# A change to a kernel

A Trainium2 kernel in raw Bass. Each change is traced through the code before it is run; then its result is given, and at the end why.

## The inputs

From the reference program:

~~~python
kernel_name = 'mk_adaln_ffn_d1_seqx_r4_ede8f9'
_drawn_inputs = setup_inputs
def setup_inputs(seed: int=0):
    np.random.seed(seed)
    _w = jnp.asarray
    def _rec_inputs():
        import jax
        import jax.numpy as jnp
        _rk = jax.random.key(seed)
        x = -0.000125 + 0.9999 * jax.random.normal(jax.random.fold_in(_rk, 1), (32, 256, 256), jnp.float32)
        _lenS = 256 - jax.random.randint(jax.random.fold_in(_rk, 7), (32,), 0, max(1, 256 // 4) + 1, jnp.int32)
        _lenS2 = 256 - jax.random.randint(jax.random.fold_in(_rk, 8), (32,), 0, max(1, 256 // 4) + 1, jnp.int32)
        cond_1024 = 0.00513981 + 1.0024 * jax.random.normal(jax.random.fold_in(_rk, 11), (32, 256), jnp.float32)
        return (x, cond_1024)
    x, cond_1024 = _rec_inputs()
    def _L0_cond_setup():
        import jax, jax.numpy as jnp
        import numpy as np
        IN_FEATURES = 256
        OUT_FEATURES = 256
        BATCH = 32
        SEQ = 256
        EPS = 1e-08
        key = jax.random.key(seed)
        k1, k2, k3 = jax.random.split(key, 3)
        Efou = jax.random.normal(k1, (BATCH, SEQ, IN_FEATURES), dtype=jnp.float32)
        y = jax.random.normal(k2, (BATCH, IN_FEATURES), dtype=jnp.float32)
        weight = jax.random.normal(k3, (IN_FEATURES, OUT_FEATURES), dtype=jnp.float32)
        return {'Efou': Efou, 'y': y, 'weight': weight}
    _L0_cond_all = _L0_cond_setup()
    _L0_cond_in = {k: v for k, v in _L0_cond_all.items() if k in ('weight',)}
    del _L0_cond_all
    def _L0_ffn_setup():
        import jax, jax.numpy as jnp
        import numpy as np
        B, S, D = (4, 512, 256)
        EXP = 4
        H = EXP * D
        E = 8
        TOP_K = 2
        key = jax.random.key(seed)
        ks = jax.random.split(key, 8)
        scale1 = 1.0 / np.sqrt(D)
        scale2 = 1.0 / np.sqrt(H)
        x = jax.random.normal(ks[0], (B, S, D), dtype=jnp.float32)
        W1 = jax.random.uniform(ks[1], (E, D, H), jnp.float32, -scale1, scale1)
        b1 = jax.random.uniform(ks[2], (E, H), jnp.float32, -scale1, scale1)
        W2 = jax.random.uniform(ks[3], (E, H, D), jnp.float32, -scale2, scale2)
        b2 = jax.random.uniform(ks[4], (E, D), jnp.float32, -scale2, scale2)
        Wr = jax.random.uniform(ks[5], (D, E), jnp.float32, -scale1, scale1)
        br = jax.random.uniform(ks[6], (E,), jnp.float32, -scale1, scale1)
        return {'input_emb': x, 'W1': W1, 'b1': b1, 'W2': W2, 'b2': b2, 'Wr': Wr, 'br': br}
    _L0_ffn_all = _L0_ffn_setup()
    _L0_ffn_in = {k: v for k, v in _L0_ffn_all.items() if k in ('W1', 'b1', 'W2', 'b2', 'Wr', 'br')}
    del _L0_ffn_all
    return {'x': x, 'cond_1024': cond_1024, 'L0_cond_weight': _L0_cond_in['weight'], 'L0_ffn_W1': _L0_ffn_in['W1'], 'L0_ffn_b1': _L0_ffn_in['b1'], 'L0_ffn_W2': _L0_ffn_in['W2'], 'L0_ffn_b2': _L0_ffn_in['b2'], 'L0_ffn_Wr': _L0_ffn_in['Wr'], 'L0_ffn_br': _L0_ffn_in['br']}
def setup_inputs(seed=0):
    import zlib
    import numpy as np
    out = dict(_drawn_inputs(seed))
    spreads = {}
    factors = {'L0_ffn_b1': 5.447, 'L0_ffn_b2': 4.419}
    for name, (base, spread) in spreads.items():
        noise = np.random.default_rng([zlib.crc32(name.encode()), seed]).standard_normal(out[name].shape)
        drawn = base * np.exp(spread * noise) if base else spread * noise
        out[name] = jnp.asarray(drawn.astype(out[name].dtype))
    for name, factor in factors.items():
        out[name] = (out[name] * factor).astype(out[name].dtype)
    return out
~~~

## The kernel

This version passes the check below. Parts that the changes do not touch are left out, as marked.

~~~python
import concourse.bass as bass
from concourse import mybir
from contextlib import ExitStack
def bass_adaln_moe_ffn(
    nc: bass.Bass,
    x: bass.AP,
    xT: bass.AP,
    condT: bass.AP,
    w: bass.AP,
    wT: bass.AP,
    wr: bass.AP,
    br: bass.AP,
# ... lines 13 to 17 left out
):
# ... lines 19 to 26 left out
    P = 128
    T, D = x.shape
    DC = D // P
    B = condT.shape[2]
    S = T // B
    ST = S // P
    NT = T // P
    E = br.shape[0]
    HC = b1.shape[2]
    NQ = experts.shape[1]
# ... lines 37 to 39 left out
    TOPK = 2
# ... lines 41 to 45 left out
    ZW = D + E
# ... lines 47 to 51 left out
    U = 8
    XG = 2
# ... lines 54 to 59 stand in the diff
    N_PICK = 17
    FAR = -3.0e38
    NOWHERE = 1024.0
    JW = 2 * E * 2
    TG = P // JW
    NTG = NT // TG
    HG = NTG // 2
    BG = 512 // P
    NSEG = 2 * E
    NJ1 = T // 2 // TB
# ... lines 70 to 83 stand in the diff
    d_rows = nc.dram_tensor("d_rows", (B, ZW), f32, kind="Internal").ap()
    ctx = ExitStack()
    with ctx:
        def sb(name, shape, dt, stack=ctx):
            return stack.enter_context(nc.sbuf_tensor(name, shape, dt))
        def sem(name):
            return ctx.enter_context(nc.semaphore(name))
# ... lines 91 to 100 left out
        b2_all = sb("b2_all", [P, E, D], f32)
        ident = sb("ident", [P, P], f32)
# ... lines 103 to 114 stand in the diff
        r_next = sb("r_next", [P, Q], f32)
        r_cur = sb("r_cur", [P, Q], f32)
        cond_sb = sb("cond_sb", [P, DC, B], f32)
        ys = sb("ys", [P, DC, B], f32)
# ... lines 119 to 127 left out
        logit = sb("logit", [P, HT, E], f32)
        expo = sb("expo", [P, HT, E], f32)
# ... lines 130 to 138 left out
        before = sb("before", [P, P], bf16)
        ones_bf = sb("ones_bf", [P, P], bf16)
        ident_bf = sb("ident_bf", [P, P], bf16)
        ones = sb("ones", [P, NSEG], f32)
# ... lines 143 to 147 left out
        col_i = sb("col_i", [P, E, NT], i32)
        mine = sb("mine", [P, TOPK, HT, E], f32)
# ... lines 150 to 156 stand in the diff
        full_e = sb("full_e", [P, E], f32)
        full_q = sb("full_q", [P, E], f32)
# ... lines 159 to 167 left out
        row_no = sb("row_no", [P, 1], f32)
        iota_row = sb("iota_row", [P, P], bf16)
        iota_col = sb("iota_col", [P, NSC], f32)
        weight_j = sb("weight_j", [P, NTG], f32)
# ... lines 172 to 174 left out
        partial = sb("partial", [P, NTG * P], bf16)
# ... lines 176 to 182 left out
        y_other = sb("y_other", [P, Q, D], f32, work)
        past_late = sb("past_late", [P, MAXB + 1, NSEG], f32, work)
        work.close()
# ... lines 186 to 195 stand in the diff
        w_m = [sb(f"w_m{u}", [P, 2, DC, ZW], f32r, stage_a) for u in range(2)]
        stage_a.close()
        stage_b = ExitStack()
        w_hi += [sb(f"w_hi{k}", [P, QW], f32r, stage_b) for k in range(NQ // 2, NQ)]
        w_lo += [sb(f"w_lo{k}", [P, QW], f32r, stage_b) for k in range(NQ // 2, NQ)]
        h = [sb(f"h{i}", [P, TB], f32, stage_b) for i in range(NHP)]
        h_hi = [sb(f"h_hi{i}", [P, TB], f32r, stage_b) for i in range(NHX)]
        h_lo = [sb(f"h_lo{i}", [P, TB], f32r, stage_b) for i in range(NHX)]
        z_hi = sb("z_hi", [P, DC, TB], f32r, stage_b)
# ... lines 205 to 218 stand in the diff
        psum = ctx.enter_context(nc.psum_tensor("psum", [P, 8, 512], f32))
        bank = [psum[:, i, :] for i in range(8)]
# ... lines 221 to 226 stand in the diff
        col_ps, table_ps = side[:, 0:NTG], side[:, NTG:NTG + NSC]
        pick_ps = bank[3].rearrange("p (k n e) -> p k n e", k=4, e=E)
# ... lines 229 to 232 left out
        part_ps = [bank[0], bank[1], side, side]
# ... lines 234 to 249 left out
        s_drep = [sem(f"s_drep{g}") for g in range(NG)]
        s_w = sem("s_w")
        s_x = [sem(f"s_x{g}") for g in range(U // XG)]
        s_xs = sem("s_xs")
        s_xhi = sem("s_xhi")
        s_xlo = sem("s_xlo")
# ... lines 256 to 261 stand in the diff
        s_chosen = sem("s_chosen")
        s_zst = [sem(f"s_zst{g}") for g in range(NG)]
# ... lines 264 to 267 left out
        s_place = sem("s_place")
# ... lines 269 to 273 left out
        s_hot = sem("s_hot")
        s_hot2 = sem("s_hot2")
        s_colhot = sem("s_colhot")
        s_negrow = sem("s_negrow")
# ... lines 278 to 285 stand in the diff
        s_tab = sem("s_tab")
        s_dec = sem("s_dec")
# ... lines 288 to 291 left out
        s_raw = [sem(f"s_raw{k}") for k in range(NQ)]
# ... lines 293 to 296 left out
        s_get = sem("s_get")
# ... lines 298 to 307 left out
        s_hhi = sem("s_hhi")
        s_hlo = sem("s_hlo")
# ... lines 310 to 315 stand in the diff
        N_BLOCKS = 5
        def back(c):
# ... lines 318 to 321 left out
            eng.wait_ge(s_blocks, N_BLOCKS)
            return eng.value_load(n_blocks[0:1, 0:1], min_val=NB_MIN, max_val=MAXB)
# ... lines 324 to 337 stand in the diff
            return z_row[b % 2] if is_early(b) else z_row[0]
# ... lines 339 to 357 left out
        def _(sp):
            sp.dma_start(cond_sb[:], condT).then_inc(s_in, 16)
            sp.dma_start(w_sb[:], w.rearrange("(c p) o -> p c o", p=P)).then_inc(s_in, 16)
            sp.dma_start(wT_sb[:], wT.rearrange("(c p) i -> p c i", p=P)).then_inc(s_in, 16)
            sp.dma_start(wr_sb[:], wr.rearrange("(c p) e -> p c e", p=P)).then_inc(s_in, 16)
            for g in range(U // XG):
                sp.dma_start(x_buf[:, g], xT[:, :, g * XG * S:(g + 1) * XG * S]).then_inc(s_x[g], 16)
            def copy_x(i):
                rows = T // INIT
                sp.dma_start(out[ds(i * rows, rows), :], x[ds(i * rows, rows), :]).then_inc(s_init, 16)
            def store_z(g):
                sp.wait_ge(s_pick, (g + 1) * N_PICK)
                sp.dma_start(z_rows[ds(g * GT * P, GT * P), :].rearrange("(n p) z -> p n z", p=P),
                             z_of_group[g]).then_inc(s_zst[g], 16)
            def load_weights(e, k):
                sp.dma_start(raw[k][:], experts[e, k]).then_inc(s_raw[k], 16)
            def load_x(i, g):
                sp.wait_ge(s_xs, ((i - 1) * U + (g + 1) * XG) * DC)
                sp.dma_start(x_buf[:, g], xT[:, :, ds((i * U + g * XG) * S, XG * S)]).then_inc(s_x[g], 16)
            copy_x(0)
            sp.dma_start(br_rep[:], br.rearrange("(a e) -> a e", a=1).to_broadcast([P, E])).then_inc(s_bias, 16)
            sp.dma_start(weight_j[:], slot_weight).then_inc(s_bias, 16)
            sp.wait_ge(s_drow, 2)
            sp.dma_start(d_rows, d_sb[:]).then_inc(s_dst, 16)
            sp.wait_ge(s_dst, 16)
            def load_d(i):
                if i >= 2:
                    sp.wait_ge(s_z, (i - 1) * U)
                sp.dma_start(d_rep[:, i % 2].rearrange("p b z -> p (b z)"),
                             d_rows[i * U:(i + 1) * U, :].rearrange("(a b) z -> a (b z)", a=1)
                             .to_broadcast([P, U * ZW])).then_inc(s_drep[i], 16)
# ... lines 389 to 393 left out
            load_x(2, 1)
# ... lines 395 to 412 stand in the diff
                copy_x(i)
            sp.wait_ge(s_get, 2 * 16 * Q)
            for i in range(EARLY_COPIES, INIT):
                sp.wait_ge(s_init, i * 16)
                copy_x(i)
            sp.wait_ge(s_early, N_EARLY)
            for g in range(1, NSEG):
                if g == E + 1:
                    sp.wait_ge(s_blocks, N_BLOCKS)
                b = sp.value_load(blocks_to[0:1, g - 1:g], min_val=0, max_val=MAXB)
                for k in range(NQ):
                    sp.wait_ge(s_raw[k], g * 16)
                    sp.wait_ge(s_wlo, b * NQ + k + 1)
                    load_weights(g % E, k)
            sp.wait_ge(s_init, INIT * 16)
        @block.gpsimd
        def _(pool):
# ... lines 430 to 433 left out
            pool.memset(ones[:], 1.0).then_inc(s_const, 1)
# ... lines 435 to 449 left out
            pool.iota(iota_row[:], pattern=[[1, P]], base=0, channel_multiplier=0, **exact).then_inc(s_const, 1)
            pool.iota(iota_col[:], pattern=[[1, NSC]], base=0, channel_multiplier=0, **exact).then_inc(s_const, 1)
            pool.iota(row_no[:], pattern=[[0, 1]], base=1, channel_multiplier=1, **exact).then_inc(s_const, 1)
# ... lines 453 to 457 left out
            for q in range(Q):
                pool.dma_start(out[T + q * P:T + (q + 1) * P, :], zero[:, 0:D]).then_inc(s_put, 16)
            def x_lo_of(b):
                pool.wait_ge(s_xhi, b + 1)
                pool.tensor_tensor(out=x_lo[b % NX][:], in0=x_s[b % NS][:], in1=x_hi[b % NX][:].bitcast(f32),
                                   op=ALU.subtract).then_inc(s_xlo, 1)
            def router_columns(b):
# ... lines 465 to 483 stand in the diff
                        out=row_of(b)[:, q, :], out_offset=None, in_=rows,
                        in_offset=bass.IndirectOffsetOnAxis(ap=index[:, b * Q + q:b * Q + q + 1], axis=0)
                    ).then_inc(s_get, 16)
            def rows_written():
                for g in range(2, NG):
                    pool.wait_ge(s_zst[g], 16)
# ... lines 490 to 503 left out
            def put_early(b):
                for q in range(Q):
                    pool.indirect_dma_start(
                        out=out, out_offset=bass.IndirectOffsetOnAxis(ap=idx_early[:, b * Q + q:b * Q + q + 1], axis=0),
                        in_=y_at(b)[:, q, :], in_offset=None, compute_op=ALU.add).then_inc(s_put, 16)
            def scatter_add(b):
# ... lines 510 to 512 left out
                for q in range(Q):
                    pool.indirect_dma_start(
                        out=out, out_offset=bass.IndirectOffsetOnAxis(ap=idx_put[:, q:q + 1], axis=0),
                        in_=y[0][:, q, :], in_offset=None, compute_op=ALU.add).then_inc(s_put, 16)
# ... lines 517 to 547 left out
            last = last_of(pool)
# ... lines 549 to 552 left out
            pool.wait_ge(s_put, (last + 2) * (16 * Q))
        @block.scalar
        def _(act):
            act.wait_ge(s_v, 1)
            act.activation(root[:], v[:], ACT.Sqrt).then_inc(s_root, 1)
            act.activation(exp_tables[:], v[:, 0, 0:1], ACT.Exp).then_inc(s_tables, 1)
            def x_s_of(b):
                if b % XG == 0:
                    act.wait_ge(s_x[b % U // XG], (b // U + 1) * 16)
                for c in range(DC):
                    act.activation(x_s[b % NS][:, c, :],
                                   x_buf[:, b % U // XG, c, (b % XG) * S:(b % XG + 1) * S],
                                   ACT.Copy, scale=ys[:, c, b:b + 1]).then_inc(s_xs, 1)
            def x_hi_of(b):
# ... lines 567 to 573 stand in the diff
                if b > NX:
# ... lines 575 to 586 stand in the diff
                for t in range(half * TG // 2, (half + 1) * TG // 2):
                    for k in range(TOPK):
                        act.activation(away[:, t, k, :], iota_row[:], ACT.Abs,
# ... lines 590 to 599 stand in the diff
                act.activation(hot[:, k, :, 1], hot[:, k, :, 0], ACT.Copy, scale=row_no[:, 0:1]).then_inc(s_hot2, 1)
            def partial_of(g):
                act.wait_ge(s_part, (g // BG + 1) * BG)
                act.activation(partial[:, g * P:(g + 1) * P], part_ps[g // BG][:, (g % BG) * P:(g % BG + 1) * P],
                               ACT.Copy, scale=weight_j[:, g:g + 1]).then_inc(s_psb, 1)
            def col_of_of(r, o, a):
                act.wait_ge(s_column, 2 * r + o + 1)
# ... lines 607 to 630 stand in the diff
                    act.wait_ge(s_h2, (b - 1) * HC + (k + 1) * CQ)
                act.activation(w_hi[k][:], raw[k][:], ACT.Copy).then_inc(s_whi, 1)
            def z_hi_of(b, fresh):
# ... lines 634 to 636 left out
                for c in range(DC):
                    act.activation(z_hi[:, c, :], zt_ps[c][:, 0:TB], ACT.Copy).then_inc(s_zhi, 1)
            def second_half(b, c):
                if (b, c) == (0, 7):
                    act.wait_ge(s_latepick, 3)
                    act.activation(expo[:], logit[:], ACT.Exp).then_inc(s_exp, 1)
                if (b, c) == (3, 6):
                    act.wait_ge(s_latepick, N_PICK)
                    for g in range(2, NG):
# ... lines 646 to 671 stand in the diff
                    partial_of(g + 1)
                if b == 8 and c in (6, 7):
                    col_of_of(1, 0, c - 6)
# ... lines 675 to 677 left out
            def block_of_act(b, fresh):
# ... lines 679 to 682 left out
                for c in range(HC):
# ... lines 684 to 686 left out
                    if act_hi(b, c):
                        act.wait_ge(s_h2, b * HC + c + 1 - NHX)
                        act.activation(h_hi[c % NHX][:], h_ps[c % HP][:, 0:TB], ACT.Relu,
                                       bias=b1_all[:, ds(e, 1), c]).then_inc(s_hhi_act, 1)
                    act.activation(h[c % NHP][:], h_ps[c % HP][:, 0:TB], ACT.Relu,
                                   bias=b1_all[:, ds(e, 1), c]).then_inc(s_relu, 1)
                    if c == 0:
                        weights_hi(b, 2, seg, fresh)
                    if c == 1:
                        act.wait_ge(s_rcur, b + 1)
                        for q in range(Q):
                            act.activation(b2_r[:, q, :], b2_all[:, ds(e, 1), :].rearrange("p a d -> p (a d)"),
                                           ACT.Copy, scale=r_cur[:, q:q + 1]).then_inc(s_b2r, 1)
# ... lines 700 to 720 left out
        def _(dve):
# ... lines 722 to 728 left out
            dve.tensor_tensor(out=ys2[:], in0=ys[:], in1=ys[:], op=ALU.mult).then_inc(s_ys, 1)
            dve.tensor_tensor(out=w2_sb[:], in0=w_sb[:], in1=w_sb[:], op=ALU.mult).then_inc(s_ys, 1)
            for c in range(DC):
                for u in range(2):
                    dve.tensor_copy(w_m[u][:, 0, c, 0:D], w_sb[:, c, :]).then_inc(s_w, 1)
            dve.wait_ge(s_w, 2 * DC)
            for c in range(DC):
                for u in range(2):
                    dve.tensor_tensor(out=w_m[u][:, 1, c, 0:D], in0=w_sb[:, c, :],
                                      in1=w_m[u][:, 0, c, 0:D].bitcast(f32), op=ALU.subtract).then_inc(s_w, 1)
# ... lines 739 to 746 left out
            dve.tensor_tensor(out=dwr[:], in0=dT[:].unsqueeze(3).to_broadcast([P, DC, B, E]),
                              in1=wr_sb[:].unsqueeze(2).to_broadcast([P, DC, B, E]), op=ALU.mult).then_inc(s_d, 1)
            dve.wait_ge(s_dr, 1)
            dve.wait_ge(s_const, N_CONST)
            for c in range(DC):
# ... lines 752 to 772 stand in the diff
                    width, tiles, zs = GT, slice(g * GT, (g + 1) * GT), z_of_group[g]
                    tie, rest, prefer_g = tie_ps, rest_ps, prefer_ps
                    counted, base = s_pick, g * N_PICK
# ... lines 776 to 780 left out
                scores = zs[:, :, D:ZW]
                first_g, second_g = picks[:, 0, tiles, :], picks[:, 1, tiles, :]
                chosen_g = chosen[:, :, tiles].rearrange("p e n -> p n e")
                prefer_all = prefer[:].unsqueeze(1).to_broadcast([P, width, E])
# ... lines 785 to 791 stand in the diff
                    bias = bias_ps if g < 2 else br_rep[:].unsqueeze(1).to_broadcast([P, width, E])
                    ins = dve.tensor_tensor(out=rest, in0=scores, in1=bias, op=ALU.add)
# ... lines 794 to 820 left out
                if n == 13:
                    dve.tensor_tensor(out=chosen_g, in0=tie, in1=first_g, op=ALU.add).then_inc(s_chosen, 1)
# ... lines 823 to 835 left out
            def last(s):
                dve.wait_ge(s, done[s.name])
# ... lines 838 to 842 left out
            def position(n, r):
                half = slice(r * HT, (r + 1) * HT)
                rank_sum = rank_late[:] if r else rank_sum_ps
                over = over_late[:] if r else over_ps
# ... lines 847 to 866 left out
                if n == 7:
                    signal(dve.tensor_reduce(place[:], mine[:], AX.X, ALU.add), s_place)
                if n == 8:
                    dve.tensor_scalar(over[:, 0], place[:], float(P), None, ALU.is_ge).then_inc(s_place, 1)
                    signal(dve.tensor_scalar(over[:, 1], place[:], float(P), None, ALU.is_lt), s_place)
# ... lines 872 to 884 stand in the diff
                    if r:
                        dve.wait_ge(s_part, HG)
                    o = 11 - n
                    dve.tensor_tensor(out=hot[:, :, :, 0, :, o], in0=picks[:, :, half, :],
                                      in1=over[:, 1 - o].unsqueeze(3).to_broadcast([P, TOPK, HT, E]),
                                      op=ALU.mult).then_inc(s_hot, 1)
                if n == 12:
                    signal(dve.tensor_single_scalar(col_i[:, :, half], ahead_i[:], P.bit_length() - 1,
                                                    op=ALU.logical_shift_right), s_place)
# ... lines 894 to 901 stand in the diff
                                  in1=(row[:] if r else row_ps)[:, :, t:t + TG].unsqueeze(3).to_broadcast([P, TOPK, TG, P]),
                                  op=ALU.is_equal).then_inc(s_rowhot, 1)
            def full_blocks():
# ... lines 905 to 911 left out
                dve.tensor_scalar(full_q[:], full_e[:], float(Q), None, ALU.mult).then_inc(s_dec, 1)
# ... lines 913 to 940 left out
            def early_column(o):
                last(s_block)
                dve.scalar_tensor_tensor(out=column[o][:, :, 0:HT], in0=column[o][:, :, 0:HT], scalar=NOWHERE,
                                         in1=at_first[:, :, 0:HT], op0=ALU.mult, op1=ALU.add).then_inc(s_column, 1)
            def late_jump(o):
                last(s_block)
                signal(dve.tensor_tensor(out=column[o][:], in0=column[o][:], in1=by_expert(jump[:], NT), op=ALU.mult), s_block)
            def late_column(o):
                last(s_block)
# ... lines 950 to 993 stand in the diff
                              in1=col_j[:, 0:HG].unsqueeze(2).to_broadcast([P, HG, NSC1]),
                              op=ALU.is_equal).then_inc(s_colhot, 1)
            dve.wait_ge(s_tab, 1)
            dve.tensor_scalar(idx_early[:], table_ps[:, 0:NSC1], -1.0, None, ALU.add).then_inc(s_idx_early, 1)
# ... lines 998 to 1161 left out
        def _(pe):
# ... lines 1163 to 1174 left out
            for ic in range(DC):
                for c in range(DC):
# ... lines 1177 to 1182 stand in the diff
                if b == 1:
                    pe.wait_ge(s_drow, 2)
                if b >= NZ:
                    pe.wait_ge(s_z, b - NZ + 1)
# ... lines 1187 to 1193 stand in the diff
                                        stop=(c == DC - 1))
                ins.then_inc(s_zps, 1)
            def ranks(r):
                half = chosen[:, :, r * HT:(r + 1) * HT]
                pe.wait_ge(s_chosen, r + 2)
# ... lines 1199 to 1216 stand in the diff
                for t in range(TG):
                    for k in range(TOPK):
                        ins = pe.matmul(part_ps[g // BG][t * JW:(t + 1) * JW, (g % BG) * P:(g % BG + 1) * P],
                                        hot[:, k, (g - r * HG) * TG + t].rearrange("p s e o -> p (s e o)"),
                                        rows[:, t, k, :], start=(k == 0), stop=(k == TOPK - 1))
                ins.then_inc(s_part, 1)
# ... lines 1223 to 1229 left out
            def table(r):
                groups, width = (NTG, NSC) if r else (HG, NSC1)
                pe.wait_ge(s_colhot, 1 + 4 * r)
                for g in range(groups):
                    pe.wait_ge(s_psb, g + 1)
# ... lines 1235 to 1246 stand in the diff
                if (b, c) == (7, 6):
                    pe.wait_ge(s_hot2, 2 * TOPK)
                    for g in range(HG, HG + BG):
# ... lines 1250 to 1253 left out
                if (b, c) == (9, 6):
                    pe.wait_ge(s_psb, NTG)
# ... lines 1256 to 1271 left out
            def first_product(b, c, fresh):
                if c % CQ == 0:
                    pe.wait_ge(s_wlo, (b + 1) * NQ + c // CQ + 1)
# ... lines 1275 to 1296 left out
            def block_of_pe(b, fresh):
                for c in range(HC):
# ... lines 1299 to 1302 left out
                        second_product(b, c - LAG, fresh)
                    if is_early(b):
# ... lines 1305 to 1310 stand in the diff
            n = blocks_of(pe)
            with pe.Fori(N1, n) as b:
                block_of_pe(b, False)
def kernel(**inputs):
# ... lines 1315 to 1318 left out
    P = 128
# ... lines 1320 to 1322 left out
    B, S, D = x.shape
    w = a["L0_cond_weight"]
    W1, W2 = a["L0_ffn_W1"], a["L0_ffn_W2"]
    E, _, H = W1.shape
    HC, DC, NQ = H // P, D // P, 4
# ... lines 1328 to 1342 left out
    JW = 4 * E
# ... lines 1344 to 1354 left out
~~~

## The check

Each version is built for the chip and then run in the instruction-level simulator with its race detector on. The run must end, and the outputs must be finite and agree with the reference within bounds. A version can fail by a data race, a semaphore race, a deadlock, NaN or inf, wrong values, a read of memory that it has not written, or a refusal by the build. The simulator fills memory that was never written with NaN and refuses most reads of bytes that still belong to an earlier tile.

## Change 1, to the kernel above

~~~diff
--- before.py
+++ after.py
@@ -54,6 +54,7 @@
     NS = 4
     NX = 4
     NZ = 3
+    NW = 4
     GT = U * ST
     NG = NT // GT
     HT = NT // 2
@@ -70,14 +71,14 @@
     N1 = -(-(TOPK * T // 2 - E * (TB - 1)) // TB)
     NSC1 = N1 * Q
     NB_MIN = -(-TOPK * T // TB)
-    HOT = 4
-    AHOT = 3
-    EARLY_ACT = (2, 5)
-    EARLY_POOL = (3,)
     ACT_HI = (3, 6, 7)
     LATE_ACT = (8, 9, 12)
-    EARLY_DVE = tuple(g for g in range(HG) if g not in EARLY_ACT + EARLY_POOL)
     LATE_DVE = tuple(g for g in range(HG, NTG) if g not in LATE_ACT)
+    HB = B // 2
+    AT_RANK = HB + 2
+    AT_COLUMN = HB + 7
+    AT_PARTS = (HB + 10, HB + 12)
+    AT_TABLE = HB + 13
     INIT = 8
     EARLY_COPIES = 3
     z_rows = nc.dram_tensor("z_rows", (T + TB, ZW), f32, kind="Internal").ap()
@@ -103,12 +104,15 @@
         ident_r = sb("ident_r", [P, P], f32r)
         zero = sb("zero", [P, ZW], f32)
         start = ExitStack()
-        w_sb = sb("w_sb", [P, DC, D], f32, start)
         wT_sb = sb("wT_sb", [P, DC, D], f32, start)
         w2_sb = sb("w2_sb", [P, DC, D], f32, start)
         dwr = sb("dwr", [P, DC, B, E], f32, start)
+        w_sb = sb("w_sb", [P, DC, D], f32, start)
         start.close()
         raw = [sb(f"raw{k}", [P, QW], f32) for k in range(NQ)]
+        early = ExitStack()
+        early_row_hot = [sb(f"early_row_hot{g}", [P, TG, TOPK, P], bf16, early) for g in range(HG)]
+        early.close()
         w_hi = [sb(f"w_hi{k}", [P, QW], f32r) for k in range(NQ // 2)]
         w_lo = [sb(f"w_lo{k}", [P, QW], f32r) for k in range(NQ // 2)]
         z_row = [sb(f"z_row{i}", [P, Q, ZW], f32) for i in range(2)]
@@ -150,7 +154,6 @@
         place = sb("place", [P, TOPK, HT], f32)
         neg_row = sb("neg_row", [P, TOPK, HT], f32)
         row = sb("row", [P, TOPK, HT], bf16)
-        row_f = sb("row_f", [P, TOPK, HT], f32)
         more = sb("more", [P, E, NJ], f32)
         count_e = sb("count_e", [P, E], f32)
         nb_e = sb("nb_e", [P, E], f32)
@@ -186,10 +189,12 @@
         z_once = sb("z_once", [P, GT, ZW], f32)
         z_of_group = (z_all[:, GT:2 * GT, :], z_once[:], z_all[:, 0:GT, :], z_all[:, GT:2 * GT, :])
         stage_a = ExitStack()
-        m_all = sb("m_all", [P, 2, DC, B * E], f32r, stage_a)
+        m_all = sb("m_all", [P, 2, DC, HB * E], f32r, stage_a)
+        m_f32 = sb("m_f32", [P, DC, HB, E], f32, stage_a)
         d_sb = sb("d_sb", [B, ZW], f32, stage_a)
         d_rep = sb("d_rep", [P, 2, U, ZW], f32, stage_a)
         x_buf = sb("x_buf", [P, U // XG, DC, XG * S], f32, stage_a)
+        w_f = [sb(f"w_f{u}", [P, DC, ZW], f32, stage_a) for u in range(NW)]
         x_s = [sb(f"x_s{u}", [P, DC, S], f32, stage_a) for u in range(NS)]
         x_hi = [sb(f"x_hi{u}", [P, DC, S], f32r, stage_a) for u in range(NX)]
         x_lo = [sb(f"x_lo{u}", [P, DC, S], f32r, stage_a) for u in range(NX)]
@@ -205,14 +210,12 @@
         z_lo = sb("z_lo", [P, DC, TB], f32r, stage_b)
         y = [sb("y0", [P, Q, D], f32, stage_b), y_other]
         b2_r = sb("b2_r", [P, Q, D], f32, stage_b)
+        row_hot = [sb(f"row_hot{g}", [P, TG, TOPK, P], bf16, stage_b) for g in range(HG)]
+        away = sb("away", [P, TG, TOPK, P], bf16, stage_b)
         hot = sb("hot", [P, TOPK, HT, 2, E, 2], bf16, stage_b)
         column = [sb(f"column{o}", [P, E, NT], f32, stage_b) for o in range(2)]
         at_first = sb("at_first", [P, E, NT], f32, stage_b)
         col_of = sb("col_of", [P, NT, 2, E, 2], bf16, stage_b)
-        row_hot = [sb(f"row_hot{g}", [P, TG, TOPK, P], bf16, stage_b) for g in range(HOT)]
-        row_hot3 = [sb(f"row_hot3_{g}", [P, TG, TOPK, P], bf16, stage_b) for g in range(len(EARLY_POOL))]
-        row_hot2 = [sb(f"row_hot2_{g}", [P, TG, TOPK, P], bf16, stage_b) for g in range(AHOT)]
-        away = sb("away", [P, TG, TOPK, P], bf16, stage_b)
         col_hot_early = sb("col_hot_early", [P, HG, NSC1], bf16, stage_b)
         past = sb("past", [P, N1, E], f32, stage_b)
         stage_b.close()
@@ -221,6 +224,8 @@
         d_ps, dr_ps = bank[0], bank[1]
         m_ps = [bank[2 + c] for c in range(DC)]
         z_ps = [psum[:, (4 + ST * u) % 8:(4 + ST * u) % 8 + ST, 0:ZW] for u in range(NZ)]
+        def z_at(b):
+            return z_ps[b % NZ if b < HB else (b + 1) % 2]
         side = bank[2]
         rank_ps = side[:, 0:E * HT].rearrange("p (e n) -> p e n", e=E)
         total_ps = side[:, E * HT:2 * E * HT].rearrange("p (e n) -> p e n", e=E)
@@ -256,6 +261,9 @@
         s_wm = sem("s_wm")
         s_zps = sem("s_zps")
         s_z = sem("s_z")
+        s_wf = sem("s_wf")
+        s_mf32 = sem("s_mf32")
+        s_zcopy = sem("s_zcopy")
         s_pickc = sem("s_pickc")
         s_pick = sem("s_pick")
         s_exp = sem("s_exp")
@@ -278,8 +286,6 @@
         s_away = sem("s_away")
         s_rowhot = sem("s_rowhot")
         s_rowhot2 = sem("s_rowhot2")
-        s_rowf = sem("s_rowf")
-        s_rowhot3 = sem("s_rowhot3")
         s_expert_bias = sem("s_expert_bias")
         s_part = sem("s_part")
         s_psb = sem("s_psb")
@@ -310,6 +316,7 @@
         s_h2 = sem("s_h2")
         s_y = sem("s_y")
         N_CONST = 20
+        N_FOLD = 2
         N_INPUTS = 4
         N_BIAS = 2
         N_EARLY = 2
@@ -324,14 +331,9 @@
         def last_of(eng):
             return eng.value_load(n_blocks[0:1, 1:2], min_val=NB_MIN - 1, max_val=MAXB - 1)
         def row_hot_at(g):
-            if g in LATE_DVE:
-                n = LATE_DVE.index(g)
-                return row_hot[n][:] if n < HOT else row_hot3[n - HOT][:]
-            if g in EARLY_DVE:
-                return row_hot[EARLY_DVE.index(g) % HOT][:]
-            if g in EARLY_POOL:
-                return row_hot3[EARLY_POOL.index(g)][:]
-            return row_hot2[(EARLY_ACT + LATE_ACT).index(g) % AHOT][:]
+            if g < HG:
+                return early_row_hot[g][:]
+            return row_hot[(LATE_DVE + LATE_ACT).index(g)][:]
         def is_early(b):
             return isinstance(b, int) and b < N1
         def row_of(b):
@@ -395,18 +397,20 @@
             load_d(2)
             load_x(2, 2)
             load_x(2, 3)
+            load_d(3)
+            store_z(0)
             load_x(3, 0)
             load_x(3, 1)
-            load_d(3)
-            store_z(0)
+            store_z(1)
             load_x(3, 2)
             load_x(3, 3)
-            store_z(1)
-            for k in range(NQ):
-                load_weights(0, k)
+            load_weights(0, 0)
             sp.dma_start(b1_all[:], b1).then_inc(s_expert_bias, 16)
             sp.dma_start(b2_all[:].rearrange("p e d -> p (e d)"),
                          b2.rearrange("(a e) d -> a (e d)", a=1).to_broadcast([P, E * D])).then_inc(s_expert_bias, 16)
+            sp.wait_ge(s_wf, HB * N_FOLD)
+            for k in range(1, NQ):
+                load_weights(0, k)
             for q in range(Q):
                 sp.dma_start(z_rows[T + q * P:T + (q + 1) * P, :], zero[:]).then_inc(s_spare, 16)
             for i in range(1, EARLY_COPIES):
@@ -465,19 +469,23 @@
                 if b >= 2:
                     pool.wait_ge(s_zps, b - 1)
                 pool.tensor_copy(w_m[b % 2][:, :, :, D:ZW], m_all[:, :, :, b * E:(b + 1) * E]).then_inc(s_wm, 1)
-            for b in range(B):
+            def folded_weights(b):
+                if b >= HB + NW:
+                    pool.wait_ge(s_zps, b - NW + 1)
+                if b % U == 0:
+                    pool.wait_ge(s_drep[b // U], 16)
+                pool.tensor_tensor(out=w_f[b % NW][:, :, 0:D], in0=w_sb[:],
+                                   in1=d_rep[:, b // U % 2, b % U:b % U + 1, 0:D].to_broadcast([P, DC, D]),
+                                   op=ALU.mult).then_inc(s_wf, 1)
+                pool.tensor_copy(w_f[b % NW][:, :, D:ZW], m_f32[:, :, b - HB, :]).then_inc(s_wf, 1)
+            for b in range(HB):
                 x_lo_of(b)
                 if b == 0:
                     pool.wait_ge(s_w, 6 * DC)
                 router_columns(b)
-            for n, g in enumerate(EARLY_POOL):
-                pool.wait_ge(s_zps, B)
-                pool.wait_ge(s_rowf, 1)
-                for t in range(TG):
-                    for k in range(TOPK):
-                        ins = pool.tensor_scalar(row_hot3[n][:, t, k, :], iota_row[:],
-                                                 row_f[:, k, g * TG + t:g * TG + t + 1], None, ALU.is_equal)
-                ins.then_inc(s_rowhot3, 1)
+            pool.wait_ge(s_mf32, DC)
+            for b in range(HB, B):
+                folded_weights(b)
             def fetch(b, index, rows):
                 for q in range(Q):
                     pool.indirect_dma_start(
@@ -567,7 +575,16 @@
                 act.wait_ge(s_xs, (b + 1) * DC)
                 act.activation(x_hi[b % NX][:], x_s[b % NS][:], ACT.Copy).then_inc(s_xhi, 1)
             act.wait_ge(s_ys, 1)
-            for b in range(B):
+            def z_copy(b):
+                act.wait_ge(s_zps, b + 1)
+                g, u = b // U, b % U
+                if b == (NG - 1) * U:
+                    act.wait_ge(s_zst[0], 16)
+                act.activation(z_of_group[g][:, u * ST:(u + 1) * ST, :], z_at(b), ACT.Copy).then_inc(s_zcopy, 1)
+            def exps(g):
+                act.wait_ge(s_pick, g * N_PICK + 3)
+                act.activation(expo[:, 0:GT], logit[:, 0:GT], ACT.Exp).then_inc(s_exp, 1)
+            for b in range(HB):
                 if b >= NS:
                     act.wait_ge(s_xlo, b - NS + 1)
                 x_s_of(b)
@@ -575,12 +592,10 @@
                     act.wait_ge(s_zps, b - NX)
                 if b >= 1:
                     x_hi_of(b - 1)
-                if b in (U + 6, 2 * U + 6):
-                    g = b // U - 1
-                    act.wait_ge(s_pick, g * N_PICK + 3)
-                    act.activation(expo[:, 0:GT], logit[:, 0:GT], ACT.Exp).then_inc(s_exp, 1)
-            act.wait_ge(s_zps, B - NX)
-            x_hi_of(B - 1)
+                if b == U + 6:
+                    exps(0)
+            act.wait_ge(s_zps, HB - NX)
+            x_hi_of(HB - 1)
             def aways(n, r, g, half):
                 if half == 0 and n >= 1:
                     act.wait_ge(s_rowhot2, n)
@@ -590,10 +605,9 @@
                                        bias=neg_row[:, k, (g - r * HG) * TG + t:(g - r * HG) * TG + t + 1]
                                        ).then_inc(s_away, 1)
             def row_hot_of(n):
-                if n >= AHOT:
-                    act.wait_ge(s_part, (EARLY_ACT + LATE_ACT)[n - AHOT] + 1)
+                act.wait_ge(s_part, HG)
                 act.wait_ge(s_away, (n + 1) * TG * TOPK)
-                act.activation(row_hot2[n % AHOT][:], away[:], ACT.Relu, bias=ones[:, 0:1],
+                act.activation(row_hot_at(LATE_ACT[n]), away[:], ACT.Relu, bias=ones[:, 0:1],
                                scale=-1.0).then_inc(s_rowhot2, 1)
             def hot_scaled(r, k):
                 act.wait_ge(s_hot, 2 * (r + 1))
@@ -607,24 +621,19 @@
                 tiles = slice(0, NT if r else HT)
                 act.activation(col_of[:, tiles, a, :, o], by_tile(column[o][:, :, tiles]), ACT.Copy,
                                bias=float(o)).then_inc(s_colof, 1)
+            for b in range(HB, HB + NS - 1):
+                act.wait_ge(s_zps, b - NS + 1)
+                x_s_of(b)
+            for b in range(HB, B):
+                z_copy(b)
+                if b + NS - 1 < B:
+                    act.wait_ge(s_zps, b)
+                    x_s_of(b + NS - 1)
+                if b == HB:
+                    exps(1)
+                if AT_COLUMN <= b < AT_COLUMN + 4:
+                    col_of_of(0, (b - AT_COLUMN) // 2, (b - AT_COLUMN) % 2)
             act.wait_ge(s_bias, N_BIAS * 16)
-            act.wait_ge(s_negrow, 1)
-            act.wait_ge(s_zps, B)
-            aways(0, 0, EARLY_ACT[0], 0)
-            for k in range(TOPK):
-                hot_scaled(0, k)
-            aways(0, 0, EARLY_ACT[0], 1)
-            row_hot_of(0)
-            aways(1, 0, EARLY_ACT[1], 0)
-            aways(1, 0, EARLY_ACT[1], 1)
-            row_hot_of(1)
-            for o in range(2):
-                for a in range(2):
-                    col_of_of(0, o, a)
-            for g in range(BG):
-                partial_of(g)
-            for g in range(BG, HG):
-                partial_of(g)
             def weights_hi(b, k, seg, fresh):
                 act.wait_ge(s_raw[k], seg * 16 + 16)
                 if not fresh:
@@ -646,26 +655,26 @@
                         act.dma_start(z_rows[ds(g * GT * P, GT * P), :].rearrange("(n p) z -> p n z", p=P),
                                       z_of_group[g]).then_inc(s_zst[g], 16)
                 if (b, c) == (5, 6):
-                    act.wait_ge(s_negrow, 2)
-                    aways(2, 1, LATE_ACT[0], 0)
+                    act.wait_ge(s_negrow, 1)
+                    aways(0, 1, LATE_ACT[0], 0)
                 if (b, c) == (5, 7):
-                    aways(2, 1, LATE_ACT[0], 1)
+                    aways(0, 1, LATE_ACT[0], 1)
                 if b == 6 and c in (0, 2):
                     hot_scaled(1, c // 2)
                 if (b, c) == (6, 3):
+                    row_hot_of(0)
+                if (b, c) == (6, 6):
+                    aways(1, 1, LATE_ACT[1], 0)
+                if (b, c) == (6, 7):
+                    aways(1, 1, LATE_ACT[1], 1)
+                if (b, c) == (7, 3):
+                    row_hot_of(1)
+                if (b, c) == (7, 6):
+                    aways(2, 1, LATE_ACT[2], 0)
+                if (b, c) == (7, 7):
+                    aways(2, 1, LATE_ACT[2], 1)
+                if (b, c) == (8, 3):
                     row_hot_of(2)
-                if (b, c) == (6, 6):
-                    aways(3, 1, LATE_ACT[1], 0)
-                if (b, c) == (6, 7):
-                    aways(3, 1, LATE_ACT[1], 1)
-                if (b, c) == (7, 3):
-                    row_hot_of(3)
-                if (b, c) == (7, 6):
-                    aways(4, 1, LATE_ACT[2], 0)
-                if (b, c) == (7, 7):
-                    aways(4, 1, LATE_ACT[2], 1)
-                if (b, c) == (8, 3):
-                    row_hot_of(4)
                 if b in (8, 9) and c in (0, 2):
                     g = HG + (b - 8) * BG + c
                     partial_of(g)
@@ -752,21 +761,22 @@
                 dve.tensor_copy(d_sb[:, c * P:(c + 1) * P], dr_ps[0:B, c * P:(c + 1) * P]).then_inc(s_drow, 1)
             dve.wait_ge(s_m, 1)
             for c in range(DC):
-                dve.tensor_copy(m_all[:, 0, c, :], m_ps[c][:, 0:B * E]).then_inc(s_w, 1)
+                dve.tensor_copy(m_all[:, 0, c, :], m_ps[c][:, 0:HB * E]).then_inc(s_w, 1)
             dve.wait_ge(s_w, 5 * DC)
             for c in range(DC):
-                dve.tensor_tensor(out=m_all[:, 1, c, :], in0=m_ps[c][:, 0:B * E],
+                dve.tensor_tensor(out=m_all[:, 1, c, :], in0=m_ps[c][:, 0:HB * E],
                                   in1=m_all[:, 0, c, :].bitcast(f32), op=ALU.subtract).then_inc(s_w, 1)
+            for c in range(DC):
+                dve.tensor_copy(m_f32[:, c].rearrange("p b e -> p (b e)"), m_ps[c][:, HB * E:B * E]).then_inc(s_mf32, 1)
             dve.wait_ge(s_w, 6 * DC)
+            dve.wait_ge(s_mf32, DC)
             dve.tensor_copy(prefer_ps, prefer[:].unsqueeze(1).to_broadcast([P, GT, E])).then_inc(s_pickc, 1)
             def z_of(b):
                 dve.wait_ge(s_zps, b + 1)
                 g, u = b // U, b % U
                 if u == 0:
                     dve.wait_ge(s_drep[g], 16)
-                if b == (NG - 1) * U:
-                    dve.wait_ge(s_zst[0], 16)
-                dve.tensor_tensor(out=z_of_group[g][:, u * ST:(u + 1) * ST, :], in0=z_ps[b % NZ],
+                dve.tensor_tensor(out=z_of_group[g][:, u * ST:(u + 1) * ST, :], in0=z_at(b),
                                   in1=d_rep[:, g % 2, u:u + 1, :].to_broadcast([P, ST, ZW]), op=ALU.mult).then_inc(s_z, 1)
             def pick_step(n, g):
                 if g < 2:
@@ -785,7 +795,9 @@
                 def over_e(a):
                     return a[:, 0:width].unsqueeze(2).to_broadcast([P, width, E])
                 if n == 1:
-                    dve.wait_ge(s_z, min(g + 1, NG - 1) * U if g < 2 else NG * U)
+                    dve.wait_ge(s_z, min(g + 1, 2) * U)
+                    if g == 2:
+                        dve.wait_ge(s_zcopy, B - HB)
                     dve.wait_ge(s_pick, min(g, 2) * N_PICK)
                     if g == 2:
                         dve.wait_ge(s_zst[1], 16)
@@ -872,13 +884,8 @@
                     done[s_place.name] += 1
                 if n == 9:
                     if r:
-                        dve.wait_ge(s_rowhot2, len(EARLY_ACT))
-                        dve.wait_ge(s_rowhot3, len(EARLY_POOL))
-                    dve.scalar_tensor_tensor(out=neg_row[:], in0=over[:, 0], scalar=float(P), in1=place[:],
-                                             op0=ALU.mult, op1=ALU.subtract).then_inc(s_negrow, 1)
-                    if r == 0:
-                        dve.scalar_tensor_tensor(out=row_f[:], in0=over[:, 0], scalar=-float(P), in1=place[:],
-                                                 op0=ALU.mult, op1=ALU.add).then_inc(s_rowf, 1)
+                        dve.scalar_tensor_tensor(out=neg_row[:], in0=over[:, 0], scalar=float(P), in1=place[:],
+                                                 op0=ALU.mult, op1=ALU.subtract).then_inc(s_negrow, 1)
                     signal(dve.scalar_tensor_tensor(out=row[:] if r else row_ps, in0=over[:, 0], scalar=-float(P),
                                                     in1=place[:], op0=ALU.mult, op1=ALU.add), s_place)
                 if n in (10, 11):
@@ -894,8 +901,6 @@
             def row_hot_of(r, g):
                 if r:
                     dve.wait_ge(s_part, HG)
-                elif EARLY_DVE.index(g) >= HOT:
-                    dve.wait_ge(s_part, EARLY_DVE[EARLY_DVE.index(g) - HOT] + 1)
                 t = (g - r * HG) * TG
                 dve.tensor_tensor(out=row_hot_at(g).rearrange("p t k r -> p k t r"),
                                   in0=iota_row[:].unsqueeze(1).unsqueeze(1).to_broadcast([P, TOPK, TG, P]),
@@ -950,44 +955,38 @@
                 dve.tensor_tensor(out=column[o][:], in0=column[o][:], in1=at_first[:], op=ALU.add).then_inc(s_column, 1)
             dve.wait_ge(s_bias, 2 * 16)
             dve.tensor_copy(bias_ps, br_rep[:].unsqueeze(1).to_broadcast([P, GT, E])).then_inc(s_pickc, 1)
-            for b in range(B):
+            for b in range(HB):
                 z_of(b)
                 if b == U:
                     dve.wait_ge(s_pickc, 2)
-                if U <= b < 3 * U:
+                if b >= U:
                     for n in PICK[b % U]:
-                        pick_step(n, b // U - 1)
-                if b == 3 * U:
-                    dve.wait_ge(s_pick, 2 * N_PICK)
-                if b == 3 * U + 1:
-                    position(1, 0)
-                if b == 3 * U + 2:
-                    position(2, 0)
-                    position(4, 0)
-                if b == 3 * U + 3:
-                    position(5, 0)
-                if b == 3 * U + 4:
-                    position(6, 0)
-                if b == 3 * U + 5:
-                    position(7, 0)
-                if b == 3 * U + 6:
-                    position(8, 0)
-                    position(9, 0)
-            position(10, 0)
-            position(11, 0)
-            last(s_place)
-            row_hot_of(0, EARLY_DVE[0])
-            row_hot_of(0, EARLY_DVE[1])
-            position(12, 0)
+                        pick_step(n, 0)
+            for n in range(1, N_PICK + 1):
+                pick_step(n, 1)
+            dve.wait_ge(s_pick, 2 * N_PICK)
+            for n in (1, 2, 4, 5, 6, 7, 8, 9, 10, 11, 12):
+                position(n, 0)
+            dve.wait_ge(s_hot, 2)
+            for k in range(TOPK):
+                dve.tensor_scalar(hot[:, k, :, 1], hot[:, k, :, 0], row_no[:, 0:1], None, ALU.mult).then_inc(s_hot2, 1)
             full_blocks()
             first_column(0)
             for o in range(2):
                 beyond(0, o)
                 early_column(o)
-            row_hot_of(0, EARLY_DVE[2])
-            row_hot_of(0, EARLY_DVE[3])
-            row_hot_of(0, EARLY_DVE[4])
+            last(s_place)
+            for g in range(HG):
+                row_hot_of(0, g)
+            def partials(n):
+                dve.wait_ge(s_part, (n + 1) * BG)
+                dve.tensor_tensor(out=partial[:, n * BG * P:(n + 1) * BG * P].rearrange("p (g r) -> p g r", g=BG),
+                                  in0=part_ps[n].rearrange("p (g r) -> p g r", g=BG),
+                                  in1=weight_j[:, n * BG:(n + 1) * BG].unsqueeze(2).to_broadcast([P, BG, P]),
+                                  op=ALU.mult).then_inc(s_psb, BG)
+            partials(0)
             early_tables()
+            partials(1)
             dve.wait_ge(s_colps, 1)
             step(dve.tensor_copy(col_j[:, 0:HG], col_ps[:, 0:HG]), s_colj)
             dve.tensor_tensor(out=col_hot_early[:], in0=iota_col[:, 0:NSC1].unsqueeze(1).to_broadcast([P, HG, NSC1]),
@@ -1177,6 +1176,18 @@
                     ins = pe.matmul(m_ps[ic][:, 0:B * E], wT_sb[:, c, ic * P:(ic + 1) * P],
                                     dwr[:, c, :, :].rearrange("p b e -> p (b e)"), start=(c == 0), stop=(c == DC - 1))
             ins.then_inc(s_m, 1)
+            def project_plain(b):
+                pe.wait_ge(s_xs, (b + 1) * DC)
+                pe.wait_ge(s_wf, (b - HB + 1) * N_FOLD)
+                if b < HB + 2:
+                    pe.wait_ge(s_z, (b - HB) * 2 + HB - 2)
+                else:
+                    pe.wait_ge(s_zcopy, b - HB - 1)
+                for j in range(ST):
+                    for c in range(DC):
+                        ins = pe.matmul(z_at(b)[:, j, :], x_s[b % NS][:, c, j * P:(j + 1) * P], w_f[b % NW][:, c, :],
+                                        start=(c == 0), stop=(c == DC - 1))
+                ins.then_inc(s_zps, 1)
             def project(b):
                 pe.wait_ge(s_xlo, b + 1)
                 pe.wait_ge(s_wm, b + 1)
@@ -1187,7 +1198,7 @@
                 for j in range(ST):
                     t = slice(j * P, (j + 1) * P)
                     for c in range(DC):
-                        zp = z_ps[b % NZ][:, j, :]
+                        zp = z_at(b)[:, j, :]
                         pe.matmul(zp, x_hi[b % NX][:, c, t], w_m[b % 2][:, 0, c, :], start=(c == 0), stop=False)
                         pe.matmul(zp, x_hi[b % NX][:, c, t], w_m[b % 2][:, 1, c, :], start=False, stop=False)
                         ins = pe.matmul(zp, x_lo[b % NX][:, c, t], w_m[b % 2][:, 0, c, :], start=False,
@@ -1199,18 +1210,13 @@
                 pe.matmul(rank_ps, before[:], half, start=True, stop=True).then_inc(s_rank, 1)
                 pe.matmul(total_ps, ones_bf[:], half, start=True, stop=True).then_inc(s_rank, 1)
             pe.wait_ge(s_w, 6 * DC)
-            for b in range(B):
+            for b in range(HB):
                 project(b)
-                if b == 3 * U:
-                    ranks(0)
             def parts(r, g):
-                if g in EARLY_ACT + LATE_ACT:
-                    n = (EARLY_ACT + LATE_ACT).index(g)
-                    pe.wait_ge(s_rowhot2, n + 1)
-                elif g in EARLY_POOL:
-                    pe.wait_ge(s_rowhot3, EARLY_POOL.index(g) + 1)
+                if g in LATE_ACT:
+                    pe.wait_ge(s_rowhot2, LATE_ACT.index(g) + 1)
                 else:
-                    pe.wait_ge(s_rowhot, (EARLY_DVE + LATE_DVE).index(g) + 1)
+                    pe.wait_ge(s_rowhot, (tuple(range(HG)) + LATE_DVE).index(g) + 1)
                 rows = row_hot_at(g)
                 if g >= HG + BG:
                     pe.wait_ge(s_psb, HG + BG)
@@ -1235,12 +1241,21 @@
                     ins = pe.matmul(table_ps[:, 0:width], partial[:, g * P:(g + 1) * P], (col_hot if r else col_hot_early)[:, g, :],
                                     start=(g == 0), stop=(g == groups - 1))
                 ins.then_inc(s_tab, 1)
-            pe.wait_ge(s_hot2, TOPK)
-            for g in range(HG):
-                parts(0, g)
-                if g == BG - 1:
+            for b in range(HB, B):
+                project_plain(b)
+                if b == AT_RANK:
+                    ranks(0)
+                if b == AT_PARTS[0]:
+                    pe.wait_ge(s_hot2, TOPK)
+                    for g in range(BG):
+                        parts(0, g)
+                if b == AT_COLUMN + 4:
                     columns(0)
-            table(0)
+                if b == AT_PARTS[1]:
+                    for g in range(BG, HG):
+                        parts(0, g)
+                if b == AT_TABLE:
+                    table(0)
             def second_half(b, c):
                 if (b, c) == (3, 1):
                     ranks(1)
@@ -1305,6 +1320,7 @@
                         second_half(b, c)
                 for c in range(HC - LAG, HC):
                     second_product(b, c, fresh)
+            pe.wait_ge(s_zcopy, B - HB)
             transpose_z(0)
             for b in range(N1):
                 block_of_pe(b, b == 0)
~~~

### Trace

1. Sizes: T=8192, DC=2, B=32, ST=2, ZW=264, U=8, HT=32, TG=4, HG=8, BG=4, HB=16. Hunks in order:
- Constants: NW=4, AT_RANK=18, AT_COLUMN=23, AT_PARTS=(26,28), AT_TABLE=29, N_FOLD=2.
- `w_sb` moves last in `start`; `early_row_hot` overlays `w_hi`/`w_lo`; `row_f` goes.
- `stage_a`: `m_all` halved, `m_f32` and `w_f` added. `stage_b`: eight `row_hot` and `away` move ahead of `hot`.
- `z_at(b)`; `s_wf`, `s_mf32`, `s_zcopy` added, `s_rowf`, `s_rowhot3` removed; `row_hot_at` rewritten.
- SP: reordered; `load_weights(0, 1..3)` behind `s_wf`.
- Pool: `folded_weights` for b=16..31; early one-hot block removed.
- ACT: `z_copy`, `exps`, second loop; late `aways` and `row_hot_of` renumbered 0..2.
- DVE: `m_f32` copy, `z_of` for b<16 only, early routing, `hot` scaling, `partials`.
- PE: `project_plain`, routing matmuls interleaved, `s_zcopy` wait before `transpose_z(0)`.

2. PSUM slots. `z_ps` is banks 4-5, 6-7, 0-1. Is a slot overwritten before it is read? b=13 used 6-7, b=14 used 0-1, b=15 used 4-5. b=16 takes slot 1 and waits `s_z` ≥ 14, which covers `z_of(13)`. b=17 takes slot 0 and waits 16, which covers `z_of(15)`. b=18 waits `s_zcopy` ≥ 1 (copy of 16); b=31 waits 14 (copy of 29, slot 0). Each wait names the last reader. `parts(0, 0..7)` write banks 0 and 1 after that wait for 16. `partials(0)` reads bank 0 after `s_part` ≥ 4 while PE moves to banks 2, 1 and 4-7. ACT reads only the z pair PE is not writing. `dve.wait_ge(s_mf32, DC)` separates the `m_ps` reads from the `prefer_ps` write. The bank of `row_ps` is defined in lines left out.

3. `w_f`. Both column ranges, `0:D` and `D:ZW`, are written per b, with two increments of `s_wf`. PE waits 2 at b=16 and 32 at b=31. Reuse at b=20 waits `s_zps` ≥ 17, the end of `project_plain(16)`; b=31 waits 28. `m_f32` is read after `s_mf32` ≥ 2. `d_rep[:, 0]` is read after `s_drep[2]`, `d_rep[:, 1]` after `s_drep[3]`. `load_d(3)` waits `s_z` ≥ 16, the new final value. All Pool operands are SBUF. The matmul is fp32 on both sides, as the `m_ps` one is, with 264 columns, inside one bank.

4. Values. Columns `0:D` become x_s·(w·d), the same product as (x_s·w)·d. The router columns lose the factor `d_rep[..., D:ZW]`. `dwr` already carries `dT`, and the DVE copy fills only `d_sb[:, 0:D]`; the writer of the remaining columns is left out, so the printed lines show no missing factor.

5. Overlay on `raw`. The four `start` tiles are 2048 B each. An expert has 2·256·1024/128 = 4096 floats per partition, so QW=1024 and each `raw` is 4096 B. `raw[0]` covers `wT_sb` and `w2_sb`, dead long before SP passes `s_z` ≥ 16. `raw[1]` covers `dwr` and `w_sb`, which Pool reads until b=31. `sp.wait_ge(s_wf, HB * N_FOLD)`, 32, holds that load back.

6. `early_row_hot` is 8×2048 = 16384 B, equal to two `w_hi` plus two `w_lo`. Its last reader is `parts(0, 7)` at b=28. `weights_hi` is defined and used after `z_copy(31)`, which waits `s_zps` ≥ 32. The Trainium skill, "TensorE: Matmul & The Clock Gate", states that matmuls finish in program order, so that increment covers the parts. This wait also replaces the removed `act.wait_ge(s_zps, B)`. The `w_lo` writer is left out.

7. `stage_b` tiles written while b=16..31 runs: `hot`, `column`, `at_first`, `col_of`, `col_hot_early`, `past`. Do they land on live `stage_a` bytes? The live part ends after `x_s`: 2048+1024+1056+16896+16384+8448+8192 = 54048 B. `x_hi`, `x_lo` and `w_m` behind it are dead once `z_of(15)` has seen `s_zps` ≥ 16. `second_half` uses b=9 under `is_early`, so N1 ≥ 10, which rules out TB=512 (N1=9). With TB=384 the tiles ahead of `hot` give 16384+12288+16384+2048 = 47104 B plus 1536 per `h` tile; five tiles clear 54048. TB, NHP and NHX are left out, so this sum cannot be finished. The same holds for total space: `stage_a` grows by 7424 B.

8. `x_s` slots. `x_s_of(16)` waits `s_zps` ≥ 13, and `project(12)` followed `s_xlo` ≥ 13. `x_s_of(19)` waits 16 for the slot of 15; `x_s_of(31)` at b=28 waits 28 for the slot of 27. `load_x(3, g)` still follows ACT's reads through `s_xs`: 36 for g=0, 48 for g=3. `z_copy(24)` carries the moved `s_zst[0]` wait for the region group 3 shares with group 0. Late picking waits `s_zcopy` ≥ 16.

9. Cycles. `exps(1)` follows `z_copy(16)` and needs `s_pick` ≥ 20, which DVE reaches after `z_of(15)`. `ranks(0)` at b=18 needs `s_chosen` ≥ 2, from step 13 of that pick. `col_of_of` at b=23 needs `s_column` ≥ 1, downstream of `ranks(0)`. `store_z(1)` at `s_pick` 34 precedes `load_x(3, 2)`, first needed by `x_s_of(28)` at b=25. `columns(0)` at 27 follows the fourth `col_of_of` at ACT's b=26. `table(0)` needs `s_colhot` 1 and `s_psb` 8, which follow PE's b=27 and 28. Every printed wait points backwards.

10. Counts. `s_negrow` ends at 1 and is waited at 1. `s_hot2` gets 2 from DVE behind `dve.wait_ge(s_hot, 2)`, then 2 from ACT, meeting `2 * TOPK`. `s_away` waits are 8, 16, 24. `s_rowhot` gives 1..8 early, then 9..13. The eight late groups have distinct `row_hot` tiles. The removed `s_rowhot2` and `s_rowhot3` waits waited for early readers of `neg_row` and `row_f`, which are gone.

11. `then_inc(s_psb, BG)` steps the semaphore 0→4→8. Waits 1..4 can be met only by `partials(0)`, waits 5..8 only by `partials(1)`. ACT's increments follow `s_part` ≥ 12, which PE raises after `table(0)`. The Trainium skill, "Trainium Kernel Development and Optimization", lists compute increments as 1; whether the build refuses 4 the Trainium skill does not say. A refusal stays possible and is not shown.

12. Weighing. No printed line yields a certain fault. The possible ones, in the order met: a build refusal over space or the increment of 4, then an overlap of `hot` with `x_s` if the `h` tiles are few. The riskiest new access is Pool's late read of `w_sb` under `raw[1]`, closed by `sp.wait_ge(s_wf, HB * N_FOLD)`. The version is expected to pass.

Verdict before the run: it passes the check (chance of passing: 72 in 100).

### Result

The version passed the check. It also gave the right result on a Trainium2 chip.

## Why change 1 passed

A near version failed with a data race:

~~~text
PsumBankConflict: PSUM bank conflict (core 0): PE WRITE(psum) and the earlier Activation READ(psum) both use PSUM bank 6, partitions 0-31, and nothing orders them: the earlier instruction is Activation instruction #81 and engine PE is only synchronized with Activation instructions through #80.
Prior Instruction I-1356 : ACT Activation wait:S[s_zps]>=31 out=[dt.float32@z_all_set+7392:[[8448, 128], [1, 528]]] in=[dt.float32@psum_set+3072:[[4096, 128], [512, 2], [1, 264]], 0, 1, 0] func=ActivationFunctionType.Copy  update:S[s_zcopy]++1
[cut]
~~~

From that version to this one (the hunks that bear on the fault; 16 others are left out):

~~~diff
--- before.py
+++ after.py
@@ -77,7 +77,7 @@
     HB = B // 2
     AT_RANK = HB + 2
-    AT_HOT = HB + 6
-    AT_COLUMN = HB + 8
-    AT_PARTS = (HB + 11, HB + 13)
+    AT_COLUMN = HB + 7
+    AT_PARTS = (HB + 10, HB + 12)
+    AT_TABLE = HB + 13
     INIT = 8
     EARLY_COPIES = 3
@@ -623,19 +622,17 @@
                 act.activation(col_of[:, tiles, a, :, o], by_tile(column[o][:, :, tiles]), ACT.Copy,
                                bias=float(o)).then_inc(s_colof, 1)
-            act.wait_ge(s_bias, N_BIAS * 16)
+            for b in range(HB, HB + NS - 1):
+                act.wait_ge(s_zps, b - NS + 1)
+                x_s_of(b)
             for b in range(HB, B):
                 z_copy(b)
+                if b + NS - 1 < B:
+                    act.wait_ge(s_zps, b)
+                    x_s_of(b + NS - 1)
                 if b == HB:
                     exps(1)
-                if b in (AT_HOT, AT_HOT + 1):
-                    hot_scaled(0, b - AT_HOT)
                 if AT_COLUMN <= b < AT_COLUMN + 4:
                     col_of_of(0, (b - AT_COLUMN) // 2, (b - AT_COLUMN) % 2)
-                if b == AT_PARTS[0]:
-                    for g in range(BG):
-                        partial_of(g)
-                if b == AT_PARTS[1]:
-                    for g in range(BG, HG):
-                        partial_of(g)
+            act.wait_ge(s_bias, N_BIAS * 16)
             def weights_hi(b, k, seg, fresh):
                 act.wait_ge(s_raw[k], seg * 16 + 16)
@@ -1315,4 +1321,5 @@
                 for c in range(HC - LAG, HC):
                     second_product(b, c, fresh)
+            pe.wait_ge(s_zcopy, B - HB)
             transpose_z(0)
             for b in range(N1):
~~~

The exposed place is the tail of the new ACT copies. Inside the loop, `project_plain(b)` waits `s_zcopy` ≥ b−17, the copy two batches back. The largest such wait is 14 at b=31, which covers `z_copy(29)`. The reads by `z_copy(30)` and `z_copy(31)` are ordered against later PE writes by `pe.wait_ge(s_zcopy, B - HB)`, value 16, placed before `transpose_z(0)`.

The near version lacks that line. I-1356 waits `s_zps`>=31, so it is `z_copy(30)`. `z_at(30)` is `z_ps[1]`, banks 6-7, and offset 3072 = 6×512. The output offset 7392 = 28×264 is row 16+6×2 of `z_all`. Batch 31 writes banks 4-5, `parts` banks 0-1 and `table` bank 2, so the bank 6 write comes after the loop. It is likely `transpose_z(0)` or the first block: the message is cut and those banks are left out. Instruction #80 is likely the last `partial_of`, which that version issued at b=29 and `table(0)` awaits through `s_psb`.

The rule comes from the Trainium skill, "PSUM — Partial Sum Buffer", and the message agrees with it. Two engines on one bank and quadrant at once raise a collision error and can read wrong data, so the semaphore must guard the bank. No chip run of the near version is shown.

The trace in hindsight. Steps 2, 3, 5 and 8 carried the forecast, and their counts recompute.

The trace missed the sharpest risk. Step 1 lists the `s_zcopy` wait before `transpose_z(0)`, but no step tests it. Step 2's "ACT reads only the z pair PE is not writing" was traced to b=31 and holds past the loop through that wait.

Step 7 guessed TB=384; steps 2, 4, 6, 7 and 9 rested partly on left-out lines.

The result settles step 12's doubts: the space fits, no race of `hot` with `x_s` was reported, and `then_inc(s_psb, BG)` built and ran correctly on the chip, although the skill lists compute increments as 1.

To carry over. When PSUM evacuation moves to another engine behind a lagged wait such as `b - HB - 1`, compute which final copies that wait never reaches. Then find the wait for the full count before PE's next stage writes PSUM.
